# A change to a kernel

A Trainium2 kernel in raw Bass for eight cores. Each change is traced through the code before it is run; then its result is given, and at the end why.

## The inputs

From the reference program:

~~~python
kernel_name = 'mk_prb_d1_jaxref_1024_7a6278'
def setup_inputs(seed: int = 0):
    np.random.seed(seed)
    _w = jnp.asarray
    def _L0_attn_setup():
        import jax, jax.numpy as jnp
        import numpy as np
        LN_EPS = 1e-05
        key = jax.random.key(seed)
        ks = jax.random.split(key, 6)
        B, L, H, N = (4, 4096, 1024, 64)
        x = jax.random.normal(ks[0], (B, L, H), dtype=jnp.float32)
        gamma = jnp.ones((H,), dtype=jnp.float32)
        beta = jnp.zeros((H,), dtype=jnp.float32)
        LR = jax.random.normal(ks[1], (N,), dtype=jnp.float32)
        LI = jax.random.normal(ks[2], (N,), dtype=jnp.float32)
        CR = jax.random.normal(ks[3], (H, N), dtype=jnp.float32)
        CI = jax.random.normal(ks[4], (H, N), dtype=jnp.float32)
        D = jax.random.normal(ks[5], (H,), dtype=jnp.float32)
        return {'x': x, 'gamma': gamma, 'beta': beta, 'LR': LR, 'LI': LI, 'CR': CR, 'CI': CI, 'D': D}
    _L0_attn_in = _L0_attn_setup()
    def _L0_ffn_setup():
        import jax, jax.numpy as jnp
        import numpy as np
        B, S, H = (4, 2048, 1024)
        F = 4096
        E = 8
        JITTER_EPS = 0.01
        def _sparse_mixer_top2(scores, jitter_eps):
            vals, idx = jax.lax.top_k(scores, 2)
            neg_inf = -jnp.inf
            m1 = vals[:, :1]
            factor1 = jnp.maximum(jnp.abs(scores), m1)
            mask1 = (m1 - scores) / factor1 > 2 * jitter_eps
            p1 = jax.nn.softmax(jnp.where(mask1, neg_inf, scores), axis=-1)
            mult1 = jnp.take_along_axis(p1, idx[:, :1], axis=-1)[:, 0]
            m2 = vals[:, 1:2]
            factor2 = jnp.maximum(jnp.abs(scores), m2)
            mask2 = (m2 - scores) / factor2 > 2 * jitter_eps
            top1_onehot = jnp.arange(scores.shape[-1])[None, :] == idx[:, :1]
            s2 = jnp.where(top1_onehot, neg_inf, scores)
            p2 = jax.nn.softmax(jnp.where(mask2, neg_inf, s2), axis=-1)
            mult2 = jnp.take_along_axis(p2, idx[:, 1:2], axis=-1)[:, 0]
            return (mult1, mult2, idx)
        key = jax.random.key(seed)
        k0, k1, k2, k3, k4 = jax.random.split(key, 5)
        hidden_states = jax.random.normal(k0, (B, S, H), dtype=jnp.float32)
        gate_w = jax.random.normal(k1, (E, H), dtype=jnp.float32) * 0.02
        w1 = jax.random.normal(k2, (E, F, H), dtype=jnp.float32) * 0.02
        w2 = jax.random.normal(k3, (E, H, F), dtype=jnp.float32) * 0.02
        w3 = jax.random.normal(k4, (E, F, H), dtype=jnp.float32) * 0.02
        return {'hidden_states': hidden_states, 'gate_w': gate_w, 'w1': w1, 'w2': w2, 'w3': w3}
    _L0_ffn_in = _L0_ffn_setup()
    _d = {
        "L0_attn_x": _L0_attn_in["x"],
        "L0_attn_gamma": _L0_attn_in["gamma"],
        "L0_attn_beta": _L0_attn_in["beta"],
        "L0_attn_LR": _L0_attn_in["LR"],
        "L0_attn_LI": _L0_attn_in["LI"],
        "L0_attn_CR": _L0_attn_in["CR"],
        "L0_attn_CI": _L0_attn_in["CI"],
        "L0_attn_D": _L0_attn_in["D"],
        "L0_ffn_gate_w": _L0_ffn_in["gate_w"],
        "L0_ffn_w1": _L0_ffn_in["w1"],
        "L0_ffn_w2": _L0_ffn_in["w2"],
        "L0_ffn_w3": _L0_ffn_in["w3"],
    }
    _x0 = _d["L0_attn_x"]
    _d["L0_attn_x"] = jax.random.normal(jax.random.fold_in(jax.random.key(seed), 1), (1, 16384, 1024), dtype=_x0.dtype)
    del _x0
    return _d
~~~

## The kernel

This version passes the check below. Parts that the changes do not touch are left out, as marked.

~~~python
import math
import numpy as np
import concourse.bass as bass
import concourse.mybir as mybir
from concourse.bass_utils import run_bass_kernel_spmd
F32 = mybir.dt.float32
BF16 = mybir.dt.bfloat16
I32 = mybir.dt.int32
AF = mybir.ActivationFunctionType
OP = mybir.AluOpType
H = 1024
L = 16384
NCORE = 8
LC = L // NCORE
T = 128
NOWN = LC // T
NPRE = (L - LC) // T
# ... lines 18 to 29 stand in the diff
NF = F // 128
NBLK = 24
NSLOT = 40
EPS = 1e-5
JIT2 = 0.02
TWO_PI = float(np.float32(2.0 * math.pi))
TWO_PI_ERR = float(np.float64(TWO_PI) - 2.0 * math.pi)
# ... lines 37 to 43 stand in the diff
    for s in range(E * NSLOT):
        places += [s] * (1 if s % NSLOT < NF else DOWN_STEPS)
    steps, pe, act, ev = {}, {}, {}, {}
    at = 0
    pair_pe = []
    def put(name, n, least):
        nonlocal at
        while places[at] < least:
            at += 1
        steps.setdefault(places[at], []).append((name, n))
        at += 1
        return places[at - 1]
# ... lines 56 to 61 stand in the diff
        return last_group
    for p in range(NPAIR):
        for k in range(4):
# ... lines 65 to 72 stand in the diff
            done += 2
        pe.setdefault(here, []).append(("pair", p))
        pair_pe.append(here)
    group(groups)
    for h in range(2):
        put("affine", h, 0)
    for h in range(2):
        last = put("u", (0, h), 0)
    slot = last + 1
    y_slot = []
    for i in range(2 * NOWN + 1):
# ... lines 84 to 91 left out
        for name in ("prod_a", "prod_b", "prod_s"):
            last = put(name, i, slot + 1)
        if j + 1 < NOWN:
            put("state", i, 0)
            last = put("u", (j + 1, h), 0)
        slot = last if last % NSLOT >= NF else last + 1
    pool = {}
    for j in range(NOWN):
# ... lines 100 to 106 stand in the diff
            where, ready = (q, i), q * NSLOT + 2 * (i - 9) + 2
            if i >= NBLK:
                where, ready = (q + 1, i - NBLK), e
        pool.setdefault(where, []).append(j)
        assert j + 2 >= NOWN or ready + 2 <= y_slot[2 * (j + 2)], (j, ready, y_slot[2 * (j + 2)])
    assert slot < E * NSLOT
    return steps, pe, act, pool
def build_program():
    nc = bass.Bass("TRN2", target_bir_lowering=False)
    d_x = nc.dram_tensor("x_shift", [L, H], F32, kind="ExternalInput").ap()
    d_mask = nc.dram_tensor("mask_pre", [128, NPRE], F32, kind="ExternalInput").ap()
    d_gw = nc.dram_tensor("gate_wT", [H, E], F32, kind="ExternalInput").ap()
    d_w13 = nc.dram_tensor("w13", [E, 16, 128, 4096], F32, kind="ExternalInput").ap()
    d_w2 = nc.dram_tensor("w2", [E, 8, 128, 4096], F32, kind="ExternalInput").ap()
    d_cr = nc.dram_tensor("CR", [H, NST], F32, kind="ExternalInput").ap()
    d_ci = nc.dram_tensor("CI", [H, NST], F32, kind="ExternalInput").ap()
    d_gamma = nc.dram_tensor("gamma", [H], F32, kind="ExternalInput").ap()
    d_beta = nc.dram_tensor("beta", [H], F32, kind="ExternalInput").ap()
    d_D = nc.dram_tensor("Dvec", [H], F32, kind="ExternalInput").ap()
    d_lr = nc.dram_tensor("LR", [NST], F32, kind="ExternalInput").ap()
# ... lines 127 to 133 stand in the diff
    HTF = A("HTF", [128, 16 * CAP], F32)
# ... lines 135 to 141 stand in the diff
    SLOTI = A("SLOTI", [128, 2 * NOWN], I32)
    PASSI = A("PASSI", [128, 64], I32)
    XROW = A("XROW", [128, NX * 48], I32)
    LISTB = A("LISTB", [128, (E + NX) * NTT * 2], F32)
    ATAB = A("ATAB", [128, GRP * 128], BF16)
    FT = A("FT", [128, 8 * 128], BF16)
    TT = A("TT", [128, 3 * H], BF16)
    CC = A("CC", [128, 2 * H], BF16)
    GBB = A("GBB", [128, 2 * H], F32)
    SSB = A("SSB", [128, 3 * 512], F32)
    OWNS = A("OWNS", [128, 64], F32)
    PST = A("PST", [128, 64], F32)
    LAM = A("LAM", [128, 64], F32)
    MASKB = A("MASKB", [128, NPRE], BF16)
    KI32 = A("KI32", [128, 1], I32)
    WRK = A("WRK", [128, 4608], F32)
    RING = [RINGF[:, i * 2048:(i + 1) * 2048].bitcast(BF16) for i in range(8)]
    HT = HTF[:, :].bitcast(BF16)
# ... lines 160 to 166 stand in the diff
    C1, C2 = CC[:, 0:H], CC[:, H:2 * H]
    GB, BB = GBB[:, 0:H], GBB[:, H:2 * H]
    SB = [SSB[:, i * 512:(i + 1) * 512] for i in range(3)]
    R1, NB1, R2 = (OWNS[:, i * 16:(i + 1) * 16] for i in range(3))
    WB = WRK[:, :].bitcast(BF16)
    XP = [GB, BB, WRK[:, 0:H], WRK[:, H:2 * H]]
    NB = [WB[:, 4096 + i * H:4096 + (i + 1) * H] for i in range(4)]
    NR = [WB[:, i * H:(i + 1) * H] for i in range(2)]
    UB = [WB[:, 2048 + i * H:2048 + (i + 1) * H] for i in range(2)]
    PR = [WB[:, 4096 + i * 512:4096 + (i + 1) * 512] for i in range(4)]
    PQ = [WB[:, 6144 + i * 512:6144 + (i + 1) * 512] for i in range(2)]
    YT = [ATAB[:, :].bitcast(F32), WRK[:, 3584:4608]]
    RP = GBB[:, :]
    KF = GBB[:, 0:H]
    PTMP = WRK[:, 0:H]
# ... lines 182 to 188 stand in the diff
    GATEF = WRK[:, 4544:4608]
    ONEHOT, BEFORE, ONES = (ROUTEB[:, i * 128:(i + 1) * 128] for i in range(3))
    RSC = [RINGF[:, 7 * 2048 + i * 128:7 * 2048 + (i + 1) * 128] for i in range(16)]
    GATEC = RSC[10][:, 0:64]
# ... lines 193 to 198 left out
    OI = RSM[:, 352:368].bitcast(I32)
    PS = [nc.alloc_psum_tensor(f"PSF{i}", [128, 512], F32) for i in range(8)]
    PBT = PS[7][:, :].bitcast(BF16)
# ... lines 202 to 244 left out
        v.reduce_sum(per_tile(3), r3(RSC[4]), axis=mybir.AxisListType.X)
        v.reduce_max(per_tile(1), r3(RSC[8]), axis=mybir.AxisListType.X)
# ... lines 247 to 260 left out
        v.reduce_sum(per_tile(6), r3(RSC[4]), axis=mybir.AxisListType.X)
# ... lines 262 to 293 left out
            v.tensor_copy(SLOTI[:, k * NOWN:(k + 1) * NOWN], RSM[:, (8 + k) * 16:(9 + k) * 16])
        return v.drain()
    def o3(a):
        return a.rearrange("p (g o) -> p g o", o=1)
# ... lines 298 to 304 stand in the diff
        return v.drain()
    def pass_extra(v):
        n = RSM[:, 160:168]
        x = RSM[:, 168:176]
        tmp = RSM[:, 176:184]
        v.tensor_scalar(x, n, float(CAP), None, OP.is_gt)
        for i in range(NX):
            v.memset(RSC[9][:, i:i + 1], float(i))
# ... lines 313 to 321 left out
        cum, alt = RSC[0][:, 0:E], RSC[0][:, E:2 * E]
        v.tensor_copy(cum, x)
        v.drain()
        for step in (1, 2, 4):
# ... lines 326 to 328 left out
            cum, alt = alt, cum
        past, here = RSC[1][:, 0:NX * E], RSC[2][:, 0:NX * E]
# ... lines 331 to 338 left out
        en, xn_, nn = RSC[3][:, 0:NX], RSC[3][:, 8:8 + NX], RSC[3][:, 16:16 + NX]
        v.reduce_sum(o3(en), p3, axis=mybir.AxisListType.X)
# ... lines 341 to 345 left out
        v.reduce_sum(o3(nn), h3, axis=mybir.AxisListType.X)
        v.tensor_scalar(en, en, float(E - 1), None, OP.min)
        v.drain()
        start, off = RSC[3][:, 24:24 + NX], RSC[3][:, 32:32 + NX]
        v.tensor_tensor(start, order, xn_, OP.subtract)
        v.drain()
        v.tensor_scalar(start, start, float(CAP), float(CAP), OP.mult, OP.add)
        v.drain()
        v.tensor_sub(nn, nn, start)
# ... lines 355 to 369 stand in the diff
        v.tensor_tensor(rows, o3(en).broadcast_to([128, NX, 48]), per_pass(RSC[9][:, 16:64]), OP.mult)
        v.drain()
        v.tensor_tensor(rows, rows, per_pass(RSC[5][:, 0:48]), OP.add)
        v.drain()
        v.tensor_copy(XROW[:, :].rearrange("p (g c) -> p g c", c=48), rows)
        return v.drain()
    def inv_sqrt(v, y, val, bits, half, tmp, rounds):
        v.tensor_scalar(bits, val.bitcast(I32), 1, None, OP.arith_shift_right)
# ... lines 378 to 404 left out
    def double(v, tab, lo, hi, m, k):
        src, dst = tab[:, lo:lo + m], tab[:, hi:hi + m]
# ... lines 407 to 445 left out
    def advance(v, h, k, add):
        src, dst = SB[cur[h]], SB[cur[2]]
# ... lines 448 to 453 left out
    SEM_NAMES = (
# ... lines 455 to 460 left out
        "pre_in_0", "pre_in_1", "pre_in_2", "pre_in_3", "pre_st", "pre_x", "pre_mm", "grp", "gb_in",
        "nr_0", "nr_1", "u_rdy", "fwd_mm", "prod", "st_ev", "inv_mm", "y_ev", "y_add_0", "y_add_1",
        "base_out", "list_in", "row_0", "row_1", "row_2", "row_3", "row_4", "xt_tr", "xt_ev",
        "ring_0", "ring_1", "ring_2", "ring_3", "ring_4", "ring_5", "ring_6", "ring_7",
        "gu_mm", "silu", "gmul", "dn_mm", "dn_ev", "tail_mm", "tail_ev", "added",
        "adds_settled", "adds_done") + tuple("tail_%d" % q for q in range(E + NX)) \
        + tuple("list_%d" % q for q in range(E, E + NX)) + tuple("own_x_%d" % j for j in range(NOWN)) \
        + tuple("xn_st_%d" % j for j in range(NTT))
# ... lines 469 to 480 stand in the diff
        own = E * NBLK // 8
        n = b // 8 + 1
        return 16 * (n if n <= own else 2 * n - own)
    def ring_sem(b):
        return sm["ring_%d" % (b % 8)]
    def entry(eng, reg, col):
        eng.reg_load(reg, PASSI[0:1, col:col + 1])
# ... lines 488 to 494 stand in the diff
        for h in range(2):
            sp.dma_start(out=LAM[64 * h:64 * h + 64, 8:9], in_=d_lr.rearrange("(p one) -> p one", one=1),
                         allow_slow_non_contiguous=True).then_inc(sm["lam_in"], 16)
            sp.dma_start(out=LAM[64 * h:64 * h + 64, 9:10], in_=d_li.rearrange("(p one) -> p one", one=1),
                         allow_slow_non_contiguous=True).then_inc(sm["lam_in"], 16)
        sp.dma_start(out=GATEF.rearrange("p (hc e) -> p hc e", e=E),
                     in_=d_gw.rearrange("(hc p) e -> p hc e", p=128),
                     allow_slow_non_contiguous=True).then_inc(sm["gate_in"], 16)
        for j in range(NOWN):
            sp.dma_start(out=XOWN[j], in_=d_x[(NPRE + j) * T:(NPRE + j + 1) * T, :]).then_inc(sm["own_x_%d" % j], 16)
        c3 = CSTG.rearrange("p (hc n) -> p hc n", n=2 * NST)
        sp.dma_start(out=c3[:, :, 0:NST], in_=d_cr.rearrange("(hc p) n -> p hc n", p=128)).then_inc(sm["c_in"], 16)
        sp.dma_start(out=c3[:, :, NST:2 * NST],
                     in_=d_ci.rearrange("(hc p) n -> p hc n", p=128)).then_inc(sm["c_in"], 16)
        sp.dma_start(out=DROW, in_=d_D.unsqueeze(0)).then_inc(sm["c_in"], 16)
        sp.wait_ge(sm["empty_ids"], 1)
        sp.wait_ge(sm["empty_w"], 1)
        sp.dma_start(out=d_list.rearrange("(c s) w -> c (s w)", s=CAP), in_=EMPTY).then_inc(sm["empty_stored"], 16)
        for j in range(NOWN):
            sp.wait_ge(sm["own_x_%d" % j], 16)
            sp.dma_start(out=d_out[j * T:(j + 1) * T, :], in_=XOWN[j]).then_inc(sm["base_out"], 16)
        for j in range(NOWN):
            sp.wait_ge(sm["own_n"], j + 1)
# ... lines 518 to 527 stand in the diff
        for q in range(E):
            load_list(q, q * LSTR)
        sp.wait_ge(sm["tables"], 1)
        for c in range(NPRE):
            if c >= 4:
                sp.wait_ge(sm["pre_x"], c - 3)
            sp.dma_start(out=XP[c % 4], in_=d_x[c * T:(c + 1) * T, :]).then_inc(sm["pre_in_%d" % (c % 4)], 16)
        sp.wait_ge(sm["pre_x"], NPRE)
        sp.dma_start(out=GB, in_=d_gamma.unsqueeze(0).partition_broadcast(128)).then_inc(sm["gb_in"], 16)
        sp.dma_start(out=BB, in_=d_beta.unsqueeze(0).partition_broadcast(128)).then_inc(sm["gb_in"], 16)
        for j in range(NOWN):
            if j >= 2:
                sp.wait_ge(sm["u_rdy"], 2 * (j - 1))
            sp.dma_start(out=NR[j % 2], in_=d_xn[j * T:(j + 1) * T, :]).then_inc(sm["nr_%d" % (j % 2)], 16)
        sp.wait_ge(sm["extra_tab"], 1)
# ... lines 543 to 546 left out
        sp.wait_ge(sm["adds_done"], 1)
        sp.wait_ge(sm["base_out"], 16 * NOWN)
        for b in range(2):
            sp.wait_ge(sm["y_add_%d" % b], 16 * NOWN // 2)
        sp.wait_ge(sm["added"], 64 * E)
        sp.wait_ge(sm["adds_settled"], E)
    def gpsimd_prog(g):
# ... lines 554 to 564 left out
        for k in range(2):
            g.iota(ids[:, :, k, 0:1], [[T, NOWN], [1, 1]], base=0, channel_multiplier=1).then_inc(sm["token_ids"], 1)
# ... lines 567 to 569 left out
        g.iota(EMPTY.bitcast(I32).rearrange("p (a w) -> p a w", w=2)[:, :, 0:1],
               [[1, CAP], [0, 1]], base=LC, channel_multiplier=0).then_inc(sm["empty_ids"], 1)
        wide = g.alloc_register("wide")
        nx = g.alloc_register("extra_passes")
        def load_block(q, i, e):
            b = q * NBLK + i
            was, wi = (b - 8) // NBLK, (b - 8) % NBLK
# ... lines 577 to 583 stand in the diff
                return
            table = (d_w13 if i < 16 else d_w2).rearrange("e i p (h c) -> (e i p h) c", h=2)
            for h in range(2):
                c = (q - E) * 2 * NBLK + 2 * i + h
                g.indirect_dma_start(
                    out=RING[b % 8][:, h * 2048:(h + 1) * 2048], out_offset=None, in_=table,
                    in_offset=bass.IndirectOffsetOnAxis(ap=XROW[:, c:c + 1], axis=0)).then_inc(ring_sem(b), 16)
        def gather_rows(q):
            g.wait_ge(list_sem(q), 16 * E if q < E else 16)
# ... lines 593 to 610 stand in the diff
                add_tile(q, 4, sm["tail_%d" % q])
        def settle_adds(q):
            g.wait_ge(sm["added"], 64 * (q + 1))
            with g.If_ne(entry(g, wide, 28 + q), 0):
                g.wait_ge(sm["tail_%d" % q], 16)
            g.sem_inc(sm["adds_settled"], 1)
        own_added = [0]
        def add_ready(q, i):
            for j in POOL_STEPS.get((q, i), ()):
                g.wait_ge(sm["y_ev"], 2 * (j + 1))
                g.dma_start(out=d_out[j * T:(j + 1) * T, :], in_=YT[j % 2],
                            accum_op=OP.add).then_inc(sm["y_add_%d" % (j % 2)], 16)
                own_added[0] += 1
# ... lines 624 to 632 left out
        for k in range(2):
            for j in range(NOWN):
                g.indirect_dma_start(
                    out=d_list[:, :], out_offset=bass.IndirectOffsetOnAxis(
                        ap=SLOTI[:, k * NOWN + j:k * NOWN + j + 1], axis=0),
                    in_=ENTRY[:, j * 4 + k * 2:j * 4 + k * 2 + 2], in_offset=None).then_inc(sm["scattered"], 16)
        for b in range(NTT):
            g.wait_ge(sm["xn_st_%d" % b], 16 * len(range(b, NOWN, NTT)))
        g.wait_ge(sm["pad_stored"], 16 * NTT)
# ... lines 642 to 644 left out
        for q in range(E):
            for i in range(NBLK):
                add_ready(q, i)
# ... lines 648 to 651 left out
                        g.wait_ge(sm["base_out"], 16 * NOWN)
                    settle_own()
                    add_rows(q - 1)
                if i == 7 and q + 1 < E:
                    gather_rows(q + 1)
                if i == 12 and q > 0:
                    settle_adds(q - 1)
        add_ready(E, 0)
        add_ready(E, 4)
        settle_own()
        add_rows(E - 1)
        settle_adds(E - 1)
        def extra(g, i):
            gather_rows(E + i)
            for b in range(NBLK):
# ... lines 667 to 671 left out
    def scalar_prog(s):
        s.wait_ge(sm["angles"], 1)
        s.activation(FAF, FP, AF.Sin, bias=NPI, scale=TWO_PI / 256.0)
        s.activation(FBF, LK, AF.Sin, bias=NPI, scale=TWO_PI / 256.0).then_inc(sm["waves"], 1)
# ... lines 676 to 683 left out
        s.activation(IA, FAF, AF.Identity, scale=WCOL)
# ... lines 685 to 687 left out
        s.activation(IAN, IA, AF.Identity, scale=-1.0)
# ... lines 689 to 691 left out
        def normal(j):
            s.wait_ge(sm["own_st"], j // 8 + 1)
            if j >= NTT:
                s.wait_ge(sm["xn_st_%d" % (j % NTT)], 16 * (j // NTT))
            s.activation(ROWS[j % NTT], XOWN[j], AF.Identity, bias=NB1[:, j:j + 1],
                         scale=R1[:, j:j + 1]).then_inc(sm["own_n"], 1)
        for j in range(NOWN):
            for h in range(2):
# ... lines 700 to 703 left out
                s.activation(XTF[n % 4], PS[n % 4][:, :], AF.Identity).then_inc(sm["xtv"], 1)
# ... lines 705 to 708 left out
        for k in range(4):
            s.wait_ge(sm["pow_tr"], k + 1)
            s.activation(ATAB[:, k * 512:(k + 1) * 512], PS[k][:, :], AF.Identity).then_inc(sm["pow_ev"], 1)
        s.activation(A1T, PS[3][:, 384:512], AF.Identity).then_inc(sm["pow_ev"], 1)
# ... lines 713 to 716 left out
        for h in range(2):
            hs = slice(h * 512, (h + 1) * 512)
            s.wait_ge(sm["resp_mm"], h + 1)
            s.activation(T1[:, hs], PS[h][:, :], AF.Identity)
            s.activation(T4[:, hs], PS[h][:, :], AF.Identity)
            s.activation(T2[:, hs], PS[2 + h][:, :], AF.Identity)
            s.drain()
            s.activation(T4[0:1, hs], PS[2 + h][0:1, :], AF.Identity)
# ... lines 725 to 742 stand in the diff
                    if j >= 2:
# ... lines 744 to 755 stand in the diff
                    s.wait_ge(sm["gu_mm"], u + 1)
# ... lines 757 to 781 stand in the diff
            experts(s, E + i)
        in_order(s, nx, extra)
    def tensor_prog(t):
# ... lines 785 to 791 left out
        def score(n):
            t.wait_ge(sm["xtv"], n + 1)
            j = n // 2
            for k in range(4):
                hc = 4 * (n % 2) + k
                mm = t.matmul(PS[7][:, j * 8:(j + 1) * 8], XTF[n % 4][:, k * 128:(k + 1) * 128],
                              GATEC[:, hc * E:(hc + 1) * E], start=(hc == 0), stop=(hc == 7), skip_group_check=True)
            mm.then_inc(sm["sc_mm"], 1)
        for n in range(2 * NOWN):
# ... lines 801 to 804 left out
            for k in range(4):
                hc = 4 * h + k
# ... lines 807 to 812 left out
        for hc in range(8):
# ... lines 814 to 826 left out
        t.matmul(PS[7][:, 256:384], ONES, ONEHOT, start=True, stop=True,
                 skip_group_check=True).then_inc(sm["rank_mm"], 1)
# ... lines 829 to 831 left out
        for i in range(GRP):
            mm = t.matmul(PS[6][:, 256:256 + NGRP], ATAB[:, i * 128:(i + 1) * 128], masks[:, i, :],
                          start=(i == 0), stop=(i == GRP - 1), skip_group_check=True)
        mm.then_inc(sm["gm_mm"], 1)
        t.wait_ge(sm["lags"], 1)
        t.wait_ge(sm["cs_ev"], 1)
        for h in range(2):
            mm = t.matmul(PS[4 + h][:, :], LK, C1F[:, h * 512:(h + 1) * 512], start=True, stop=True)
        mm.then_inc(sm["taps_mm"], 1)
# ... lines 841 to 847 left out
        wide = t.alloc_register("wide")
        rows = t.alloc_register("rows")
        flips = [0]
        halves = [0]
        def flip_rows(t, q, k):
            n = q * NTT + k
            t.wait_ge(sm["row_%d" % k], 16 * (q + 1))
            if n > 0:
                t.wait_ge(sm["xt_ev"], n)
# ... lines 857 to 859 left out
        def inverse(i, flipped):
# ... lines 861 to 863 left out
            t.wait_ge(sm["xt_ev"], flipped)
# ... lines 865 to 869 left out
            t.matmul(PS[7][:, :], IB, PR[3], start=False, stop=True,
                     skip_group_check=True).then_inc(sm["inv_mm"], 1)
        def forward(i):
# ... lines 873 to 878 left out
            mm = t.matmul(PS[5][:, :], FB, u, start=True, stop=True, skip_group_check=True)
            if j + 1 < NOWN:
                mm = t.matmul(PS[6][:, :], A1T, u, start=True, stop=True, skip_group_check=True)
            mm.then_inc(sm["fwd_mm"], 1)
        def prefix_pair(p):
            for c in (2 * p, 2 * p + 1):
                g, i = c // GRP, c % GRP
                t.wait_ge(sm["pre_x"], c + 1)
# ... lines 887 to 889 left out
                for h in range(2):
                    mm = t.matmul(PS[4 + h][:, :], a, NB[c % 4][:, h * 512:(h + 1) * 512], start=(i == 0),
                                  stop=(i == GRP - 1), skip_group_check=True)
            mm.then_inc(sm["pre_mm"], 1)
        def between(slot, flipped):
            for step, n in PE_STEPS.get(slot, ()):
                if step == "pair":
                    prefix_pair(n)
                if step == "half":
                    if n > 0:
                        inverse(n - 1, flipped)
                    if n < 2 * NOWN:
                        forward(n)
# ... lines 903 to 928 stand in the diff
                    if done > 0:
                        t.wait_ge(sm["y_ev"], done)
                    flip_rows(t, q + 1, (f - 16) // 2)
                if q + 1 < E and f >= 16:
# ... lines 933 to 982 stand in the diff
            flip_rows(t, 0, k)
        t.wait_ge(sm["resp_ev"], 2)
        t.wait_ge(sm["gm_ev"], 1)
        for q in range(E):
            experts(t, q)
        def extra(t, i):
            t.wait_ge(sm["y_ev"], 2 * NOWN)
            for k in range(NTT):
# ... lines 991 to 993 left out
    def vector_prog(v):
# ... lines 995 to 1001 left out
        v.sem_inc(sm["empty_w"], 1)
# ... lines 1003 to 1073 left out
        for j in range(NOWN):
            v.wait_ge(sm["own_x_%d" % j], 16)
            at = (j % 16) * 12
# ... lines 1077 to 1129 left out
        v.tensor_copy(PST[:, 48:48 + NGRP], PS[6][:, 256:256 + NGRP]).then_inc(sm["gm_ev"], 1)
        v.memset(PST[:, 56:57], 0.0)
# ... lines 1132 to 1136 left out
        v.tensor_add(KF[0:1], KF[0:1], DROW)
        v.drain().then_inc(sm["taps"], 1)
        pass_extra(v).then_inc(sm["extra_tab"], 1)
        v.wait_ge(sm["resp_ev"], 2)
# ... lines 1141 to 1148 stand in the diff
                    w = 1 if step == "stat1" else 0
                    c = 2 * n + w
                    v.wait_ge(sm["pre_in_%d" % (c % 4)], 16 * (c // 4 + 1))
                    v.bn_stats(PST[:, 12 * w:12 * w + 6], XP[c % 4][:, 0:512])
                    v.bn_stats(PST[:, 12 * w + 6:12 * w + 12], XP[c % 4][:, 512:1024])
                    v.drain()
                if step == "stat2":
                    for w in range(2):
                        v.bn_aggr(PST[:, 24 + 2 * w:26 + 2 * w], PST[:, 12 * w:12 * w + 12])
# ... lines 1158 to 1163 left out
                if step == "stat3":
# ... lines 1165 to 1168 left out
                    if n >= 2:
                        v.wait_ge(sm["pre_x"], 2 * n - 2)
# ... lines 1171 to 1173 left out
                    v.drain().then_inc(sm["pre_st"], 1)
                if step == "group":
                    g, h = n
                    if h == 0:
                        rs = PST[:, 56:58]
                        v.wait_ge(sm["pre_mm"], 8 * (g + 1))
# ... lines 1180 to 1185 left out
                        if g == 0:
                            v.wait_ge(sm["pad_stored"], 16 * NTT)
                    advance(v, h, 11, PS[4 + h][:, :]).then_inc(sm["grp"], 1)
                if step == "affine":
# ... lines 1190 to 1192 left out
                    src, dst = SB[cur[n]], SB[cur[2]]
# ... lines 1194 to 1224 left out
        def experts(v, q):
            for f in range(NF):
                for c in range(2):
                    u = unit(q, f, c)
# ... lines 1229 to 1236 stand in the diff
                    between(q * NSLOT + f)
            for k in range(8):
                if q < E:
                    between(q * NSLOT + NF + k)
        for k in range(NTT):
# ... lines 1242 to 1245 left out
        nx = v.alloc_register("extra_passes")
# ... lines 1247 to 1259 left out
def kernel(L0_attn_x, L0_attn_gamma, L0_attn_beta, L0_attn_LR, L0_attn_LI,
           L0_attn_CR, L0_attn_CI, L0_attn_D, L0_ffn_gate_w, L0_ffn_w1,
           L0_ffn_w2, L0_ffn_w3):
    x = np.ascontiguousarray(np.asarray(L0_attn_x, dtype=np.float32)[0])
    gate_wT = np.ascontiguousarray(np.asarray(L0_ffn_gate_w, np.float32).T)
    w1 = np.asarray(L0_ffn_w1, np.float32).reshape(E, 16, 2, 128, 8, 128)
    w3 = np.asarray(L0_ffn_w3, np.float32).reshape(E, 16, 2, 128, 8, 128)
    w13 = np.empty((E, 16, 128, 2, 2, 8, 128), np.float32)
# ... lines 1268 to 1274 stand in the diff
        "CR": np.ascontiguousarray(np.asarray(L0_attn_CR, np.float32)),
        "CI": np.ascontiguousarray(np.asarray(L0_attn_CI, np.float32)),
        "gamma": np.asarray(L0_attn_gamma, np.float32),
        "beta": np.asarray(L0_attn_beta, np.float32),
        "Dvec": np.asarray(L0_attn_D, np.float32),
        "LR": np.asarray(L0_attn_LR, np.float32),
        "LI": np.asarray(L0_attn_LI, np.float32),
# ... lines 1282 to 1307 left out
~~~

## The check

Each version is built for the chip and then run in the instruction-level simulator with its race detector on. The run must end, and the outputs must be finite and agree with the reference within bounds. A version can fail by a data race, a semaphore race, a deadlock, NaN or inf, wrong values, a read of memory that it has not written, or a refusal by the build. The simulator fills memory that was never written with NaN and refuses most reads of bytes that still belong to an earlier tile. The race detector takes semaphore waits and drains, with what follows from them, as order. Queue order serves between TensorE's matmuls and transposes, except in the row-tile case below; on another engine it does not order a compute instruction's write after an earlier compute instruction's read, whatever the distance. It also counts as data races, when nothing orders them, two engines on one PSUM bank and 32-partition quadrant, reads included; two matmuls from different row tiles of one tiling mode into one bank and quadrant; and two Pool instructions in which different Q7 cores both read or both write the same 16 partitions, the cores being counted from each operand's start partition. A wait on an engine's compute instruction covers its earlier compute instructions. Most reads of SBUF or PSUM bytes last written under another tensor's name are refused, padding included.

## Change 1, to the kernel above

~~~diff
--- before.py
+++ after.py
@@ -18,12 +18,14 @@
 GRP = 16
 NGRP = NPRE // GRP
 NPAIR = NPRE // 2
-CAP = 640
+CAP = 576
 LSTR = 4 * CAP
-CHUNK = ((0, 256), (256, 384))
-WIDTHS = (480, 512, 528, 560)
-NTT = CAP // T
-NX = 6
+CHUNK = ((0, 256), (256, 320))
+MIDWIDTH = 544
+TILE_ROWS = (128, 128, 128, 128, 64)
+NTT = len(TILE_ROWS)
+FULL = 4 * T
+NX = 7
 NST = 64
 E = 8
 F = 4096
@@ -37,7 +39,7 @@
 HALF_PI = 0.5 * math.pi
 PI_C = float(np.float32(math.pi))
 MAGIC = float(0x5F3759DF)
-PRE_SPAN = 5 * E * 9
+PRE_SPAN = 350
 DOWN_STEPS = 5
 def plan():
     places = []
@@ -56,6 +58,7 @@
     total = 4 * NPAIR + 2 * NGRP
     done = 0
     groups = 0
+    act_at = 0
     def group(g):
         for h in range(2):
             last_group = put("group", (g, h), pair_pe[8 * g + 7] + 1)
@@ -65,8 +68,11 @@
             at = max(at, done * PRE_SPAN // total)
             last = put("stat%d" % k, p, 0)
             done += 1
-        act.setdefault(last + 1, []).append(("norm", p))
-        here = last + 3
+        one = max(last + 1, act_at)
+        act_at = one if one % NSLOT >= NF else one + 1
+        act.setdefault(one, []).append(("norm", 2 * p))
+        act.setdefault(act_at, []).append(("norm", 2 * p + 1))
+        here = max(last + 3, act_at + 1)
         if p > 0 and p % 8 == 0:
             here = max(here, group(groups) + 1)
             groups += 1
@@ -100,7 +106,7 @@
         e = y_slot[2 * j + 1]
         q, r = e // NSLOT, e % NSLOT
         if r >= NF:
-            where, ready = (q + 1, (r - NF) // 4 * 4), e
+            where, ready = (q + 1, min(r - NF + 1, 7)), e
         else:
             i = r // 2 + 9
             i = 13 if i < 13 else i
@@ -127,7 +133,7 @@
     d_li = nc.dram_tensor("LI", [NST], F32, kind="ExternalInput").ap()
     d_out = nc.dram_tensor("out", [LC + CAP, H], F32, kind="ExternalOutput").ap()
     d_xn = nc.dram_tensor("xn_rows", [LC + CAP, H], BF16, kind="Internal").ap()
-    d_list = nc.dram_tensor("expert_lists", [E * LSTR, 2], F32, kind="Internal").ap()
+    d_list = nc.dram_tensor("expert_lists", [E * LSTR + CAP, 2], F32, kind="Internal").ap()
     DVE_STEPS, PE_STEPS, ACT_STEPS, POOL_STEPS = plan()
     A = nc.alloc_sbuf_tensor
     RINGF = A("RINGF", [128, 8 * 2048], F32)
@@ -135,7 +141,7 @@
     XTB = A("XTB", [128, 2 * 8 * CAP], BF16)
     ROWB = A("ROWB", [128, NTT * H], BF16)
     YBB = A("YBB", [128, NTT * H], F32)
-    SILT = A("SILT", [128, 2 * 384], BF16)
+    SILT = A("SILT", [128, 2 * 320], BF16)
     IDB = A("IDB", [128, 128], BF16)
     IDF = A("IDF", [128, 128], F32)
     ENTRY = A("ENTRY", [128, NOWN * 4], F32)
@@ -160,7 +166,8 @@
     XT = [XTB[:, 0:8 * CAP], XTB[:, 8 * CAP:16 * CAP]]
     ROWS = [ROWB[:, i * H:(i + 1) * H] for i in range(NTT)]
     YB = [YBB[:, i * H:(i + 1) * H] for i in range(NTT)]
-    XOWN = [HTF[:, i * H:(i + 1) * H] for i in range(10)] + YB + [XT[1][:, 0:2 * H].bitcast(F32)]
+    XOWN = [HTF[:, i * H:(i + 1) * H] for i in range(9)] + YB + [
+        XT[1][:, i * 2 * H:(i + 1) * 2 * H].bitcast(F32) for i in range(2)]
     XTF = [XT[0][:, i * H:(i + 1) * H].bitcast(F32) for i in range(4)]
     A1T, FA, FB, IA, IAN, IB, GP, GQ = (FT[:, i * 128:(i + 1) * 128] for i in range(8))
     T1, T2, T4 = (TT[:, i * H:(i + 1) * H] for i in range(3))
@@ -182,7 +189,7 @@
     C1F = WRK[:, H:2 * H]
     CSTG = SSB[:, 0:H]
     DROW = TT[0:1, 0:2 * H].bitcast(F32)
-    EMPTY = WRK[0:E * LSTR // CAP, 2048:2048 + 2 * CAP]
+    EMPTY = WRK[0:E * LSTR // CAP + 1, 2048:2048 + 2 * CAP]
     RSM = WRK[:, 3328:3712]
     ROUTEB = WRK[:, 3712:3904].bitcast(BF16)
     FAF, FBF, FP, LK, ONESF = (WRK[:, 3904 + i * 128:4032 + i * 128] for i in range(5))
@@ -298,7 +305,7 @@
     def pass_counts(v):
         n = RSM[:, 160:168]
         v.tensor_scalar(RSC[4][:, 0:8], n, float(CAP), None, OP.min)
-        v.tensor_scalar(RSC[4][:, 8:16], n, float(CAP - T), None, OP.is_gt)
+        v.tensor_scalar(RSC[4][:, 8:16], n, float(FULL), None, OP.is_gt)
         v.drain()
         v.tensor_copy(PASSI[:, 0:8], RSC[4][:, 0:8])
         v.tensor_copy(PASSI[:, 28:36], RSC[4][:, 8:16])
@@ -355,15 +362,13 @@
         v.tensor_scalar(off, start, 0.0, float(LSTR - CAP), OP.max, OP.min)
         v.drain()
         v.scalar_tensor_tensor(off, en, float(LSTR), off, OP.mult, OP.add)
-        v.tensor_scalar(RSC[4][:, 36:42], nn, float(CAP - T), None, OP.is_gt)
-        v.tensor_scalar(RSC[4][:, 8:14], nn, float(CAP), 0.0, OP.min, OP.max)
-        v.tensor_copy(RSC[4][:, 42:48], en)
-        v.drain()
-        v.tensor_copy(RSC[4][:, 48:54], off)
-        v.tensor_copy(RSC[4][:, 54:55], cum[:, E - 1:E])
-        v.drain()
-        v.tensor_copy(PASSI[:, 8:14], RSC[4][:, 8:14])
-        v.tensor_copy(PASSI[:, 36:55], RSC[4][:, 36:55])
+        v.tensor_scalar(RSC[4][:, 36:36 + NX], nn, float(FULL), None, OP.is_gt)
+        v.drain()
+        v.tensor_copy(RSC[4][:, 48:48 + NX], off)
+        v.tensor_copy(RSC[4][:, 56:57], cum[:, E - 1:E])
+        v.drain()
+        v.tensor_copy(PASSI[:, 36:36 + NX], RSC[4][:, 36:36 + NX])
+        v.tensor_copy(PASSI[:, 48:57], RSC[4][:, 48:57])
         def per_pass(a):
             return a.rearrange("p (o c) -> p o c", o=1).broadcast_to([128, NX, 48])
         rows = RINGF[:, 7 * 2048 + 6 * 128:7 * 2048 + 6 * 128 + NX * 48].rearrange("p (g c) -> p g c", c=48)
@@ -469,12 +474,16 @@
     sm = {n: nc.alloc_semaphore(n) for n in SEM_NAMES}
     def unit(q, f, c):
         return (q * NF + f) * 2 + c
-    def unit_bank(q, u):
-        return 2 * ((u + q) % 2)
-    def down(q, hh, t):
-        return q * 8 + hh * 4 + t
-    def down_bank(q, n):
-        return (n + 2 * (q % 2)) % 4
+    def unit_bank(u):
+        return 2 * (u % 2)
+    def down_pair(q, n, pair):
+        return q * 16 + 2 * n + pair + 1
+    def down_bank(qq, j):
+        return (3 * qq + j) % 4
+    def down_out(qq, k):
+        n = TILE_ROWS[k]
+        bank = PS[down_bank(qq, 0 if k == 4 else 1 + k // 2)]
+        return bank[0:n, (k % 2) * 256:(k % 2) * 256 + 256]
     def list_sem(q):
         return sm["list_in" if q < E else "list_%d" % q]
     def ring_full(b):
@@ -488,7 +497,7 @@
         return reg
     def in_order(eng, reg, body, i=0):
         if i < NX:
-            with eng.If_cmp(entry(eng, reg, 54), i, comp_op="IS_GT"):
+            with eng.If_cmp(entry(eng, reg, 56), i, comp_op="IS_GT"):
                 body(eng, i)
                 in_order(eng, reg, body, i + 1)
     def sync_prog(sp):
@@ -518,10 +527,11 @@
             sp.dma_start(out=d_xn[j * T:(j + 1) * T, :], in_=ROWS[j % NTT]).then_inc(sm["xn_st_%d" % (j % NTT)], 16)
         sp.wait_ge(sm["pad_zero"], 1)
         for t in range(NTT):
-            sp.dma_start(out=d_xn[LC + t * T:LC + (t + 1) * T, :],
-                         in_=SSB[:, 0:512].bitcast(BF16)).then_inc(sm["pad_stored"], 16)
+            n = TILE_ROWS[t]
+            sp.dma_start(out=d_xn[LC + t * T:LC + t * T + n, :],
+                         in_=SSB[0:n, 0:512].bitcast(BF16)).then_inc(sm["pad_stored"], 16)
         def load_list(q, row):
-            rows = d_list[row:row + CAP, :] if isinstance(row, int) else d_list[bass.ds(row, CAP), :]
+            rows = d_list[row:row + NTT * T, :] if isinstance(row, int) else d_list[bass.ds(row, NTT * T), :]
             sp.dma_start(out=LISTB[:, q * 2 * NTT:(q + 1) * 2 * NTT].rearrange("p (t w) -> p t w", w=2),
                          in_=rows.rearrange("(t p) w -> p t w", p=128)).then_inc(list_sem(q), 16)
         sp.wait_ge(sm["scattered"], 16 * 2 * NOWN)
@@ -577,7 +587,7 @@
             if b >= 8 and wi < 16:
                 g.wait_ge(sm["gu_mm"], unit(was, 2 * wi + 1, 1) + 1)
             elif b >= 8:
-                g.wait_ge(sm["dn_mm"], down(was, (wi - 16) // 4, 3) + 1)
+                g.wait_ge(sm["dn_mm"], down_pair(was, wi - 16, 1))
             if e is not None:
                 src = d_w13[e, i] if i < 16 else d_w2[e, i - 16]
                 g.dma_start(out=RING[b % 8], in_=src).then_inc(ring_sem(b), 16)
@@ -593,18 +603,20 @@
             if q > 0:
                 g.wait_ge(sm["xt_tr"], NTT * q)
             for t in range(NTT):
-                at = LISTB[:, (q * NTT + t) * 2:(q * NTT + t) * 2 + 1].bitcast(I32)
+                n = TILE_ROWS[t]
+                at = LISTB[0:n, (q * NTT + t) * 2:(q * NTT + t) * 2 + 1].bitcast(I32)
                 g.indirect_dma_start(
-                    out=ROWS[t], out_offset=None, in_=d_xn[:, :],
+                    out=ROWS[t][0:n, :], out_offset=None, in_=d_xn[:, :],
                     in_offset=bass.IndirectOffsetOnAxis(ap=at, axis=0)).then_inc(sm["row_%d" % t], 16)
         def add_tile(q, t, sem):
-            at = LISTB[:, (q * NTT + t) * 2:(q * NTT + t) * 2 + 1].bitcast(I32)
+            n = TILE_ROWS[t]
+            at = LISTB[0:n, (q * NTT + t) * 2:(q * NTT + t) * 2 + 1].bitcast(I32)
             g.indirect_dma_start(
                 out=d_out[:, :], out_offset=bass.IndirectOffsetOnAxis(ap=at, axis=0),
-                in_=YB[t], in_offset=None, compute_op=OP.add).then_inc(sem, 16)
+                in_=YB[t][0:n, :], in_offset=None, compute_op=OP.add).then_inc(sem, 16)
         def add_rows(q):
-            g.wait_ge(sm["dn_ev"], 8 * (q + 1))
-            g.wait_ge(sm["tail_ev"], 2 * (q + 1))
+            g.wait_ge(sm["dn_ev"], 16 * (q + 1))
+            g.wait_ge(sm["tail_ev"], 4 * (q + 1))
             for t in range(4):
                 add_tile(q, t, sm["added"])
             with g.If_ne(entry(g, wide, 28 + q), 0):
@@ -725,18 +737,16 @@
             s.activation(T2[0:1, hs], PS[h][0:1, :], AF.Identity, scale=0.0)
             s.drain().then_inc(sm["resp_ev"], 1)
         s.wait_ge(sm["pass_tab"], 1)
-        wide = s.alloc_register("wide")
         nx = s.alloc_register("extra_passes")
         def between(slot):
             for step, n in ACT_STEPS.get(slot, ()):
                 if step == "norm":
-                    s.wait_ge(sm["pre_st"], n + 1)
-                    for c in (2 * n, 2 * n + 1):
-                        if c >= 4:
-                            s.wait_ge(sm["pre_mm"], c // 2 - 1)
-                        k = c % 4
-                        s.activation(NB[k], XP[k], AF.Identity, bias=PST[:, 44 + k:45 + k],
-                                     scale=PST[:, 40 + k:41 + k]).then_inc(sm["pre_x"], 1)
+                    s.wait_ge(sm["pre_st"], n // 2 + 1)
+                    if n >= 4:
+                        s.wait_ge(sm["pre_mm"], n // 2 - 1)
+                    k = n % 4
+                    s.activation(NB[k], XP[k], AF.Identity, bias=PST[:, 44 + k:45 + k],
+                                 scale=PST[:, 40 + k:41 + k]).then_inc(sm["pre_x"], 1)
                 if step == "y":
                     j, h = n // 2, n % 2
                     s.wait_ge(sm["inv_mm"], n + 1)
@@ -744,12 +754,12 @@
                         s.wait_ge(sm["y_add_%d" % (j % 2)], 16 * (j // 2))
                     s.activation(YT[j % 2][:, h * 512:(h + 1) * 512], PS[7][:, :],
                                  AF.Identity).then_inc(sm["y_ev"], 1)
-        def weigh(q, hh, t, src):
-            w = (q * NTT + t) * 2 + 1
-            return s.activation(YB[t][:, hh * 512:(hh + 1) * 512], src[:, :], AF.Identity,
-                                scale=LISTB[:, w:w + 1])
+        def weigh(q, qq, k):
+            n = TILE_ROWS[k]
+            w = (q * NTT + k) * 2 + 1
+            return s.activation(YB[k][0:n, qq * 256:(qq + 1) * 256], down_out(qq, k), AF.Identity,
+                                scale=LISTB[0:n, w:w + 1])
         def experts(s, q):
-            entry(s, wide, 28 + q)
             for f in range(NF):
                 for c in range(2):
                     u = unit(q, f, c)
@@ -757,25 +767,24 @@
                     if u >= 2:
                         s.wait_ge(sm["gmul"], u - 1)
                     n = CHUNK[c][1]
-                    s.activation(SILT[:, (u % 2) * 384:(u % 2) * 384 + n], PS[unit_bank(q, u)][:, 0:n],
+                    s.activation(SILT[:, (u % 2) * 320:(u % 2) * 320 + n], PS[unit_bank(u)][:, 0:n],
                                  AF.Silu).then_inc(sm["silu"], 1)
                 if q < E:
                     between(q * NSLOT + f)
             s.wait_ge(list_sem(q), 16 * E if q < E else 16)
             if q > 0:
                 s.wait_ge(sm["adds_settled"], q)
-            for hh in range(2):
-                with s.If_ne(wide, 0):
-                    s.wait_ge(sm["tail_mm"], 2 * q + hh + 1)
-                    weigh(q, hh, 4, PS[down_bank(q, hh * 5)]).then_inc(sm["tail_ev"], 1)
-                with s.Else():
-                    s.sem_inc(sm["tail_ev"], 1)
-                for t in range(4):
-                    d = down(q, hh, t)
-                    s.wait_ge(sm["dn_mm"], d + 1)
-                    weigh(q, hh, t, PS[down_bank(q, hh * 5 + 1 + t)]).then_inc(sm["dn_ev"], 1)
-                    if q < E:
-                        between(q * NSLOT + NF + hh * 4 + t)
+            for n in range(8):
+                qq = n // 2
+                if n % 2 == 1:
+                    s.wait_ge(sm["tail_mm"], 4 * q + qq + 1)
+                    weigh(q, qq, 4).then_inc(sm["tail_ev"], 1)
+                    for pair in range(2):
+                        s.wait_ge(sm["dn_mm"], down_pair(q, n, pair))
+                        for k in (2 * pair, 2 * pair + 1):
+                            weigh(q, qq, k).then_inc(sm["dn_ev"], 1)
+                if q < E:
+                    between(q * NSLOT + NF + n)
         for q in range(E):
             experts(s, q)
         def extra(s, i):
@@ -903,26 +912,41 @@
         inverses = []
         for slot in range(E * NSLOT):
             inverses.append(sum(1 for k in range(slot) for step, n in PE_STEPS.get(k, ()) if step == "half" and n > 0))
-        def gate_up(q, width):
-            xt = XT[q % 2]
+        def gate_up_unit(q, f, c, n):
+            b = q * NBLK + f // 2
+            u = unit(q, f, c)
+            o = CHUNK[c][0]
+            for m in range(2):
+                for hc in range(8):
+                    w = ((f % 2) * 16 + m * 8 + hc) * 128
+                    mm = t.matmul(PS[unit_bank(u) + m][:, 0:n], RING[b % 8][:, w:w + 128],
+                                  XT[q % 2][:, hc * CAP + o:hc * CAP + o + n],
+                                  start=(hc == 0), stop=(hc == 7), skip_group_check=True)
+            return mm
+        def gate_up(q):
             for f in range(NF):
                 b = q * NBLK + f // 2
                 if f % 2 == 0:
                     t.wait_ge(ring_sem(b), ring_full(b))
-                for c, (o, n) in enumerate(CHUNK):
+                for c in range(2):
                     u = unit(q, f, c)
-                    n = min(n, width - o)
                     if u >= 2:
                         t.wait_ge(sm["gmul"], u - 1)
-                    if q > 0 and f == 0:
-                        t.wait_ge(sm["dn_ev"], 8 * q - (2 if c == 0 else 0))
-                    for m in range(2):
-                        for hc in range(8):
-                            w = ((f % 2) * 16 + m * 8 + hc) * 128
-                            mm = t.matmul(PS[unit_bank(q, u) + m][:, 0:n], RING[b % 8][:, w:w + 128],
-                                          xt[:, hc * CAP + o:hc * CAP + o + n],
-                                          start=(hc == 0), stop=(hc == 7), skip_group_check=True)
-                    mm.then_inc(sm["gu_mm"], 1)
+                    if q > 0 and f == 0 and c == 0:
+                        t.wait_ge(sm["tail_ev"], 4 * q)
+                        t.wait_ge(sm["dn_ev"], 16 * q - 4)
+                    if q > 0 and f == 0 and c == 1:
+                        t.wait_ge(sm["dn_ev"], 16 * q)
+                    if c == 0 or q >= E:
+                        gate_up_unit(q, f, c, CHUNK[c][1]).then_inc(sm["gu_mm"], 1)
+                        continue
+                    with t.If_cmp(rows, FULL, comp_op="IS_LE"):
+                        gate_up_unit(q, f, c, FULL - CHUNK[c][0]).then_inc(sm["gu_mm"], 1)
+                    with t.Else():
+                        with t.If_cmp(rows, MIDWIDTH, comp_op="IS_LE"):
+                            gate_up_unit(q, f, c, MIDWIDTH - CHUNK[c][0]).then_inc(sm["gu_mm"], 1)
+                        with t.Else():
+                            gate_up_unit(q, f, c, CHUNK[c][1]).then_inc(sm["gu_mm"], 1)
                 flipped = NTT * (q + 1)
                 if q + 1 < E and f in (16, 18, 20, 22, 24):
                     done = inverses[q * NSLOT + f]
@@ -933,50 +957,59 @@
                     flipped += min((f - 16) // 2 + 1, NTT)
                 if q < E:
                     between(q * NSLOT + f, flipped)
-        def fitting(q, widths):
-            if not widths:
-                gate_up(q, CAP)
-                return
-            with t.If_cmp(rows, widths[0], comp_op="IS_LE"):
-                gate_up(q, widths[0])
-            with t.Else():
-                fitting(q, widths[1:])
+        def project(q, n, k):
+            b = q * NBLK + 16 + n
+            rows_k = TILE_ROWS[k]
+            for i in range(16):
+                f = (n % 2) * 16 + i
+                opens = f == 0 and k % 2 == 0
+                mm = t.matmul(down_out(n // 2, k), HT[:, f * CAP + k * T:f * CAP + k * T + rows_k],
+                              RING[b % 8][:, i * 256:(i + 1) * 256],
+                              start=opens, stop=(f == NF - 1), skip_group_check=True)
+            return mm
+        def short_tile(q, n):
+            if n % 2 == 0:
+                project(q, n, 4)
+            else:
+                project(q, n, 4).then_inc(sm["tail_mm"], 1)
+        def down_projection(q):
+            flipped = NTT * (q + 2 if q + 1 < E else q + 1)
+            for n in range(8):
+                b = q * NBLK + 16 + n
+                qq = n // 2
+                t.wait_ge(ring_sem(b), ring_full(b))
+                if n == 0:
+                    t.wait_ge(sm["gmul"], unit(q, NF - 1, 0) + 1)
+                if n == 1:
+                    t.wait_ge(sm["gmul"], unit(q, NF - 1, 1) + 1)
+                if n % 2 == 0 and qq >= 2:
+                    t.wait_ge(sm["dn_ev"], 16 * q + 4 * (qq - 1))
+                if q < E:
+                    with t.If_ne(wide, 0):
+                        short_tile(q, n)
+                    if n % 2 == 1:
+                        with t.Else():
+                            t.sem_inc(sm["tail_mm"], 1)
+                else:
+                    short_tile(q, n)
+                for pair in range(2):
+                    if n == 0 and pair == 1:
+                        t.wait_ge(sm["gmul"], unit(q, NF - 1, 1) + 1)
+                    if n % 2 == 0 and qq >= 1 and pair == 0:
+                        t.wait_ge(sm["tail_ev"], 4 * q + qq)
+                    if n % 2 == 0 and qq >= 1 and pair == 1:
+                        t.wait_ge(sm["dn_ev"], 16 * q + 4 * (qq - 1) + 2)
+                    project(q, n, 2 * pair)
+                    project(q, n, 2 * pair + 1).then_inc(sm["dn_mm"], 1)
+                if q < E:
+                    between(q * NSLOT + NF + n, flipped)
         def experts(t, q):
-            entry(t, wide, 28 + q)
-            entry(t, rows, q)
+            if q < E:
+                entry(t, wide, 28 + q)
+                entry(t, rows, q)
             t.wait_ge(sm["xt_ev"], NTT * (q + 1))
-            fitting(q, WIDTHS if q < E else ())
-            flipped = NTT * (q + 2 if q + 1 < E else q + 1)
-            def project(hh, k, first):
-                dst = PS[down_bank(q, hh * 5 + (0 if k == 4 else 1 + k))]
-                if first and hh == 0:
-                    t.wait_ge(sm["gmul"], unit(q, NF - 1, 0) + 1)
-                for f in range(NF):
-                    b = q * NBLK + 16 + hh * 4 + f // 8
-                    if first and f % 8 == 0:
-                        t.wait_ge(ring_sem(b), ring_full(b))
-                    if first and hh == 0 and f == NF - 1:
-                        t.wait_ge(sm["gmul"], unit(q, NF - 1, 1) + 1)
-                    mm = t.matmul(dst[:, :], HT[:, f * CAP + k * T:f * CAP + (k + 1) * T],
-                                  RING[b % 8][:, (f % 8) * 512:(f % 8 + 1) * 512],
-                                  start=(f == 0), stop=(f == NF - 1), skip_group_check=True)
-                return mm
-            for hh in range(2):
-                if hh == 1:
-                    t.wait_ge(sm["dn_ev"], down(q, 0, 0) + 1)
-                with t.If_ne(wide, 0):
-                    project(hh, 4, True).then_inc(sm["tail_mm"], 1)
-                with t.Else():
-                    t.sem_inc(sm["tail_mm"], 1)
-                for k in range(4):
-                    n = hh * 5 + 1 + k
-                    if n == 4 or n == 9:
-                        t.wait_ge(sm["tail_ev"], 2 * q + hh + 1)
-                    elif n > 5:
-                        t.wait_ge(sm["dn_ev"], down(q, (n - 4) // 5, (n - 4) % 5 - 1) + 1)
-                    project(hh, k, k == 0).then_inc(sm["dn_mm"], 1)
-                    if q < E:
-                        between(q * NSLOT + NF + hh * 4 + k, flipped)
+            gate_up(q)
+            down_projection(q)
         for k in range(NTT):
             if k == 0:
                 t.wait_ge(sm["entries"], 1)
@@ -1141,8 +1174,9 @@
         v.drain().then_inc(sm["tables"], 1)
         def take_rows(q, k):
             v.wait_ge(sm["xt_tr"], q * NTT + k + 1)
-            dst = XT[q % 2].rearrange("p (hc n) -> p hc n", n=CAP)[:, :, k * T:(k + 1) * T]
-            v.tensor_copy(dst, PBT[:, 0:1024].rearrange("p (hc n) -> p hc n", n=T)).then_inc(sm["xt_ev"], 1)
+            n = TILE_ROWS[k]
+            dst = XT[q % 2].rearrange("p (hc n) -> p hc n", n=CAP)[:, :, k * T:k * T + n]
+            v.tensor_copy(dst, PBT[:, 0:1024].rearrange("p (hc n) -> p hc n", n=T)[:, :, 0:n]).then_inc(sm["xt_ev"], 1)
         def between(slot):
             for step, n in DVE_STEPS.get(slot, ()):
                 if step in ("stat0", "stat1"):
@@ -1229,8 +1263,8 @@
                     v.wait_ge(sm["silu"], u + 1)
                     o, n = CHUNK[c]
                     v.tensor_mul(HT[:, f * CAP + o:f * CAP + o + n],
-                                 SILT[:, (u % 2) * 384:(u % 2) * 384 + n],
-                                 PS[unit_bank(q, u) + 1][:, 0:n]).then_inc(sm["gmul"], 1)
+                                 SILT[:, (u % 2) * 320:(u % 2) * 320 + n],
+                                 PS[unit_bank(u) + 1][:, 0:n]).then_inc(sm["gmul"], 1)
                 if q + 1 < E and f in (16, 18, 20, 22, 24):
                     take_rows(q + 1, (f - 16) // 2)
                 if q < E:
@@ -1268,7 +1302,7 @@
     w13[:, :, :, :, 0] = w1.transpose(0, 1, 5, 2, 4, 3)
     w13[:, :, :, :, 1] = w3.transpose(0, 1, 5, 2, 4, 3)
     w13 = w13.reshape(E, 16, 128, 4096)
-    w2 = np.asarray(L0_ffn_w2, np.float32).reshape(E, 2, 512, 4, 8, 128)
+    w2 = np.asarray(L0_ffn_w2, np.float32).reshape(E, 4, 256, 2, 16, 128)
     w2 = np.ascontiguousarray(w2.transpose(0, 1, 3, 5, 4, 2)).reshape(E, 8, 128, 4096)
     com = {
         "gate_wT": gate_wT, "w13": w13, "w2": w2,
~~~

### Trace

1. Hunks in order.
- Constants: CAP 576, chunks 256 and 320, five row tiles (the last of 64), NX 7.
- `plan()`: PRE_SPAN 350, norms split into single chunks with `act_at`, new Pool key `min(r - NF + 1, 7)`.
- Layout: `d_list` gains CAP rows beyond `E * LSTR`, SILT shrinks, XOWN is 9+5+2, EMPTY has one more partition.
- Tables: PASSI columns 36..42, 48..54 and 56.
- Banks: `unit_bank`, `down_pair`, `down_bank`, `down_out`.
- Pad store, gather and add trimmed to tile rows; list load and ring wait rewritten.
- ScalarE: single norms, `weigh` over 256-column quarters.
- TensorE: width choice per unit, down projection as 8 blocks.
- VectorE: `take_rows` and gmul widths. Host: w2 as four 256-column quarters.

2. Layout. HTF has 16*576 = 9216 columns = 9*1024, so nine XOWN fit. XT[1] has 4608 bf16 and two XOWN take 4096. 9+5+2 = 16. EMPTY is columns 2048..3199, below RSM at 3328, and 33*576 = 19008 = 8*2304+576 list rows. The furthest extra list starts at 7*2304+1728 = 17856 and reads 640 rows, to 18496, inside 19008.

3. Extra tables. 4096 entries over 576 give at most 7 extra passes, as NX. Rows take 336 columns from RSC[6], ending in RSC[8], clear of RSC[9]. `RSC[4][:, 48:57]` also copies column 55, which this function does not write; RSC[4] was filled 128 wide for the `r3(RSC[4])` reductions, and no printed line reads entry 55. `in_order` reads 56, written from `cum`. Closed.

4. Accumulation with two tiles in a bank. `opens = f == 0 and k % 2 == 0`: tile 0 clears the bank's bits, its block runs, then tile 1 writes columns 256..511 without start. The Trainium skill's PSUM page says a matmul without `first_mm` overwrites where the bit is clear, and disjoint columns are allowed. At n odd both halves add. Tile 4 has its own bank, partitions 0..63. Correct.

5. Bank reuse. (tile 4, pair 0, pair 1) is qq=0: 0,1,2; qq=1: 3,0,1; qq=2: 2,3,0; qq=3: 1,2,3.
- qq=1 pair 0 on bank 0 waits `tail_ev` 4q+1. Pair 1 on bank 1 waits `dn_ev` 16q+2.
- qq=2 tile 4 on bank 2 waits 16q+4. qq=3 tile 4 on bank 1 waits 16q+8.
- Next gate: banks 0,1 need `tail_ev` 4q and `dn_ev` 16q-4 in next-q counting; banks 2,3 need 16q.
All covered.

6. Does the unconditional `weigh(q, qq, 4)` read a bad bank when `wide` is 0? Bank 0 holds gate data, bank 3 holds gate data in 256 columns at least, banks 2 and 1 hold earlier pairs. ScalarE has waited on a later `gu_mm` or `dn_mm` for each, and VectorE's last read of bank 3 lies behind the `gmul` wait before pair 1. The result goes to YB[4], which is added only under If_ne. No fault.

7. gmul reads 320 columns when only 256 were written. Banks 2 and 3 were filled whole by `resp_mm` and later by the 512-column pairs, so the stale columns are written data. No NaN source shows.

8. Norm split: n=4 waits `pre_mm` 1 (pair 0 frees NB[0]); n=5 the same. Pair slots are at least `act_at + 1`, so TensorE asks only for norms of earlier slots. Down slots allow both norms in one slot. No cycle.

9. Pool keys. Who calls `add_ready`? The loop calls it for q<8, i<24; afterwards only `add_ready(E, 0)` and `add_ready(E, 4)`. The old key `(r - NF) // 4 * 4` gave only 0 or 4. The new one gives 1..7. Does any tile fall in q=7's down slots? The plan must be run.

10. Pre phase. Places per expert: 32 + 8*5 = 72. Pair 55, k=3: done = 220+12+3 = 235, 235*350//238 = 345; 345-288 = 57, slot 160+32+5 = 197. Norms at 198, pair at max(200, 199) = 200. Group 6 needs slot 201: place 361. Group, affine and u take 361..366, slots 201..206. `slot` = 207.

11. Half steps. In gate slots five puts from slot+1 make the next slot +6; in down slots all five fit in one slot, next +1.
- Slots for i=0..4: 207, 213, 219, 225, 231. Puts of i=4 land in 232.
- i=5..12: 232..239. i=12 puts at 240..244.
- i=13..17: 245, 251, 257, 263, 269. Puts of i=17 land at 270, 271, 272.
- i=18..25: 272..279. i=25 puts at 280..284.
- i=26..29: 285, 291, 297, 303. i=29 puts 304..308, `slot` 309.
- i=30 (j=15, three puts): 310, 311, 312; 312%40 = 32, `slot` 312.
- i=31: puts in 313. i=32: slot 313.

12. The lines that append to `y_slot` are left out. TensorE's "half" n does `inverse(n - 1)`, so tile 15's second half is inverted at slot 313. In the down region halves are one slot apart and share PS[7], so one offset for all halves must put ScalarE's y in the same or next slot; two later would have TensorE at s+1 wait on ScalarE at s+2, which at an odd `n` needs later down matmuls. So e is 313 or 314.

13. r = 33 or 34 and the key is (8, 2) or (8, 3). Neither is 0 or 4. Correction to a narrower reading: i=30 is at slot 309, so tile 14's half (i=30) gives r = 29 or 30, key (7, 23) or (8, 0), both served. Tile 15 alone is missed.

14. Effect: its accumulate DMA is never issued. `y_add_1` gets seven increments of 16, 112. SyncE ends with `sp.wait_ge(sm["y_add_%d" % b], 16 * NOWN // 2)`, 128 for b=1. No other printed line raises it. `settle_own`'s body is unprinted, but `own_added` grows only inside `add_ready`, so it gives no rescue.

15. Host w2: reshape (E,4,256,2,16,128), transposed to (quarter, half, partition, 16, 256), matches `RING[..., i*256]` and block n = 2*qq + half. Correct.

16. Weighing: banks, tables and sizes close. The one fault is the Pool key set against two unchanged tail calls; it is fixed by the plan, the same on every schedule. The residual doubt is the unprinted y placement. Forecast: SyncE's last `y_add_1` wait never ends.

Verdict before the run: it deadlocks (chance of passing: 13 in 100).

### Result

The version deadlocked.

~~~text
DeadlockException: Deadlock detected!
simulate(): machine quiescent with 5 timeline(s) still parked — deadlock:
  The program has branches, so an instruction said to be still to come may never run.
  Core 0: SP is stuck at I-494 (EventSemaphore): y_add_1 (Sem171) is 112 and must be >= 128. Everything found on this core that adds to it has run; PL I-1253 (DMACopy, kernel.py:633) is the last in program order.
  Core 0: PE is stuck at I-51182 (EventSemaphore): barrier_Pool_Activation_PE_DVE_SP_release (Sem97) is 0 and must be >= 1. PL I-51189 (EventSemaphore) would add 4, but comes 1 instruction after I-51188, where PL is stuck.
  Core 0: PL is stuck at I-51188 (EventSemaphore): barrier_Pool_Activation_PE_DVE_SP_gather (Sem96) is 3 and must be >= 4. SP I-51185 (Drain) would add 1, but comes 4 instructions after I-494, where SP is stuck.
  Core 0: ACT is stuck at I-51180 (EventSemaphore): barrier_Pool_Activation_PE_DVE_SP_release (Sem97) is 0 and must be >= 1. PL I-51189 (EventSemaphore) would add 4, but comes 1 instruction after I-51188, where PL is stuck.
  Core 0: DVE is stuck at I-51184 (EventSemaphore): barrier_Pool_Activation_PE_DVE_SP_release (Sem97) is 0 and must be >= 1. PL I-51189 (EventSemaphore) would add 4, but comes 1 instruction after I-51188, where PL is stuck.
~~~

## Trying a fix

Steps 9, 13 and 14 found it. `y_add_1` at 112 against 128 is tile 15's missing add, filed under a key that the two tail `add_ready` calls skip. The tail has to serve all keys up to 7; restoring the old key would undo the finer placement.

~~~diff
--- before.py
+++ after.py
@@ -669,6 +669,6 @@
                 if i == 12 and q > 0:
                     settle_adds(q - 1)
-        add_ready(E, 0)
-        add_ready(E, 4)
+        for i in range(8):
+            add_ready(E, i)
         settle_own()
         add_rows(E - 1)
~~~

Every key that `min(r - NF + 1, 7)` or the gate branch can give for expert E is now served, in tile order, so `y_add_1` reaches 128. Pool then waits for `y_ev` 32, which needs no later Pool work, since all blocks of expert 7 are issued by then. The risk is a fault in the final values that the deadlock hid, or one in the left-out `settle_own`; both look small. Chance of passing: 89 in 100.

The patched version passed the check.

The run confirms that serving all eight keys ends the wait, and this check finds no second fault behind it; the patched version was not run on a chip. The patch cures the fault, adds no order beyond tile 15's own add and gives up nothing: a key without a tile issues nothing. Mapping only the expert-E keys to 0 in `plan()` should also mend it (not run). That all of expert 7's blocks are issued by then leans on left-out lines.

## Why change 1 failed

A wait needs increments that some instruction issues; the rule comes from the code. Before the change `(r - NF) // 4 * 4` gave only 0 or 4 in the down slots, and that protected the two tail calls. The assert in `plan()` compares `ready` with a later y slot, never whether a call serves the key, and `j + 2 >= NOWN` exempts the last two tiles. A chip would hang on the same wait (not run).

The trace in hindsight. The forecast was right. Steps 9 to 14 are the deciding ones, and they hold. Recounted: place 345 is slot 197, the half steps begin at slot 207, i=30 sits at 309 and i=32 at 313. Steps 11 and 12 rest on left-out lines 84 to 91, which place the halves and append to `y_slot`; step 12 brackets e as 313 or 314; both give an unserved key, and the result does not say which. Step 3's filling of `RSC[4]` and step 7's `resp_mm` writes also lean on left-out lines. Step 14's doubt about `settle_own` is settled: Pool reached the final barrier. The patched version keeps the banks, tables and sizes of steps 2 to 8, so nothing there fails this check.

To carry over. When a change alters the formula for a schedule key, list every value it can give and match them against each place that consumes keys, hand-written tail calls after the main loop included; then compute where the last items land.
